# A change to a kernel

A Trainium2 kernel in raw Bass. Each change is traced through the code before it is run; then its result is given, and at the end why.

## The inputs

From the reference program:

~~~python
kernel_name = 'mk_gnn_preln_d4_gnn_r8_78c9fd'
~~~

The reference program's inputs, by name, type and shape:

~~~text
x: float32 [6250, 64]
src: int32 [206250]
dst: int32 [206250]
edge_type_16: int32 [206250]
edge_type_32: int32 [206250]
edge_weight: float32 [206250]
L1_gnn_beta: float32 [2]
L2_gnn_weight: float32 [16, 64, 64]
L3_gnn_basis: float32 [30, 64, 64]
L3_gnn_coeff: float32 [32, 30]
L3_gnn_self_weight: float32 [64, 64]
L3_gnn_bias: float32 [64]
~~~

## The kernel

This version passes the check below. Parts that the changes do not touch are left out, as marked.

~~~python
import concourse.bass as bass
from concourse import mybir
from contextlib import ExitStack
F32 = mybir.dt.float32
BF16 = mybir.dt.bfloat16
I32 = mybir.dt.int32
ALU = mybir.AluOpType
ACT = mybir.ActivationFunctionType
AX = mybir.AxisListType.X
P = 128
# ... lines 11 to 20 stand in the diff
RANGE = 40.0
class Plan:
    def __init__(self, nodes, edges, rel_a, rel_b, bases):
        self.nodes, self.edges = nodes, edges
        self.rel_a, self.rel_b, self.bases = rel_a, rel_b, bases
        self.blocks = -(-nodes // P)
        self.last = nodes - (self.blocks - 1) * P
        self.lanes, self.cols = P, -(-edges // P)
        self.full, self.rest = edges // self.cols, edges % self.cols
# ... lines 30 to 33 left out
            ends.append(min(ends[-1] + 12, self.stages))
        self.ends = sorted(set(ends))
# ... lines 36 to 46 stand in the diff
        self.rnd, self.slot = rnd, slot
        self.two, self.three, self.six = slot % 2, slot % 3, slot % PIPE
        self.g = rnd * ring + slot
def gnn_program(nc, x, src, dst, type_a, type_b, weight, beta, w_a, basis, coeff, w_self, bias, out):
    pl = Plan(x.shape[0], src.shape[0], w_a.shape[0], coeff.shape[0], basis.shape[0])
    NB, LANES, COLS, NI, NG = pl.blocks, pl.lanes, pl.cols, pl.items, pl.groups
    CH = pl.stage
    FULL = NB - 1 if pl.last < P else NB
    def scratch(name, shape, dt=F32):
# ... lines 56 to 61 left out
    ctx = ExitStack()
    with ctx:
        def sb(name, shape, dt=F32):
            return ctx.enter_context(nc.sbuf_tensor(name, shape, dt))
# ... lines 66 to 75 stand in the diff
        def zcol(k, dt=F32):
            return Z[0:LANES, k * COLS:(k + 1) * COLS].bitcast(dt) if dt != F32 else Z[0:LANES, k * COLS:(k + 1) * COLS]
# ... lines 78 to 84 left out
        typ_b = weights[0:LANES, 0:COLS].bitcast(I32)
        o = COLS + 2 * PC * P
# ... lines 87 to 92 stand in the diff
        basis_sb = pd[0:pl.bases, 0:D * D].bitcast(F32)
        relw_sb = pd[0:pl.rel_b, D * D:2 * D * D].bitcast(F32)
        o = 0
        x_sb = Z[:, o:o + NB * D].rearrange("p (b f) -> p b f", f=D)
# ... lines 97 to 102 left out
        sq = Z[:, o:o + NB * D].rearrange("p (b f) -> p b f", f=D)
        o += NB * ROW
        rows = Z[:, o:o + RING * ITEMS * ROW].rearrange("p (s j f) -> p s j f", s=RING, j=ITEMS)
        o += RING * ITEMS * ROW
# ... lines 107 to 119 stand in the diff
        ident = sb("ident", [P, P])
# ... lines 121 to 138 stand in the diff
        guard = sb("guard", [P, 1])
        node_no = sb("node_no", [P, 2])
# ... lines 141 to 147 stand in the diff
        pen_t = sb("pen_t", [P, 3, ITEMS * P], BF16)
        score = sb("score", [P, 3, ITEMS])
# ... lines 150 to 159 stand in the diff
        out_sum = sb("out_sum", [P, NB])
        col_a = sb("col_a", [P, NB])
        col_b = sb("col_b", [P, NB])
        col_c = sb("col_c", [P, NB])
# ... lines 164 to 176 stand in the diff
        iota_made, consts_made = sem("iota_made"), sem("consts_made")
        relw_made, relw_kept, relw_stored = sem("relw_made"), sem("relw_kept"), sem("relw_stored")
        pads_made, pads_stored = sem("pads_made"), sem("pads_stored")
        counted, offsets_made, first_made, first_col_made = sem("counted"), sem("offsets_made"), sem("first_made"), sem("first_col_made")
        first_col_kept, reached_made, block_made = sem("first_col_kept"), sem("reached_made"), sem("block_made")
        blocks_ready = sem("blocks_ready")
# ... lines 183 to 190 left out
        high_made, piece_made, piece_used, out_summed = sem("high_made"), sem("piece_made"), sem("piece_used"), sem("out_summed")
# ... lines 192 to 195 left out
        dve_asks_act, act_answers = sem("dve_asks_act"), sem("act_answers")
# ... lines 197 to 203 stand in the diff
        chunk_made = [sem(f"chunk_made{k}") for k in range(4)]
        chunk_kept = [sem(f"chunk_kept{k}") for k in range(4)]
# ... lines 206 to 208 left out
        gathered = [sem(f"gathered{s}") for s in range(RING)]
# ... lines 210 to 218 stand in the diff
        class Pass:
            def __init__(self, kind, every, gather, own, column=0, table=None):
                self.kind, self.column, self.table = kind, column, table
                self.every = every * NG
                self.gather = gather * NG
# ... lines 224 to 269 stand in the diff
        ON_DVE = [(), (1,)]
# ... lines 271 to 276 left out
        def copy_piece(eng, copy, k, at, c):
            slot = at.slot * PER[k] + c
# ... lines 279 to 285 stand in the diff
            for s in chunk_stored:
                sp.sem_inc(s, 1)
            for s in chunk_kept:
                sp.sem_inc(s, 2)
            whole = pl.full * COLS
# ... lines 291 to 297 stand in the diff
                sp.dma_start(wgt_c[pl.full:P, pl.rest:COLS], weight[0:COLS - pl.rest].unsqueeze(0)).then_inc(loaded_w, 16)
            sp.dma_start(basis_sb, basis.rearrange("b i o -> b (i o)")).then_inc(loaded_basis, 16)
            sp.dma_start(coeff_t[:, :], coeff.rearrange("r b -> b r"), allow_slow_non_contiguous=True).then_inc(loaded_basis, 16)
            sp.dma_start(bias_sb[:, :], bias.unsqueeze(0).to_broadcast([P, D])).then_inc(loaded_small, 16)
# ... lines 302 to 382 left out
        def _(act):
# ... lines 384 to 397 left out
            def work(ps_):
                e, own = ps_.every, ps_.own
# ... lines 400 to 405 left out
                def penalty(at):
                    nc.scalar.activation(pen_t[:, at.three, :], p_t[:, at.two, 0:ITEMS * P], ACT.Identity,
                                         bias=neg_big[:, 0:1], scale=BIG).then_inc(pen_made, 1)
                def exponentials(at):
                    act.wait_ge(shift_made, done(own + at.g))
                    act.wait_ge(msg_made, done(ps_.gather + at.g - 2))
# ... lines 412 to 419 stand in the diff
                    nc.scalar.copy(score_b[:, at.two, :], score[:, at.three, :]).then_inc(scored_b, 1)
                def hot_widened(at):
                    act.wait_ge(summed, done(e + at.g - 2))
                    nc.scalar.copy(hot_f[:, at.two, :, :], hot[:, at.six, :, :]).then_inc(hot_f_made, 1)
                steps = []
# ... lines 425 to 465 left out
            root(col_a[:, :])
            build(1)
# ... lines 468 to 474 stand in the diff
            def link(ins):
                steps[0] += 1
                ins.then_inc(dve_step, 1)
                dve.wait_ge(dve_step, steps[0])
# ... lines 479 to 491 left out
            v.engine_nop().then_inc(tails_made, 1)
            dve.wait_ge(iota_made, 2)
            v.tensor_scalar(ident[:, :], iota[:, 0:P], lane[:, 0:1], None, ALU.is_equal)
            v.tensor_scalar(ident_b[:, :], iota[:, 0:P], lane[:, 0:1], None, ALU.is_equal)
# ... lines 496 to 505 stand in the diff
            dve.wait_ge(extremes_turned, 1)
            link(v.reduce_max(spread_of[:, 0:2], p_max[0:1, 0:2 * P].rearrange("p (k l) -> p k l", k=2), AX))
# ... lines 508 to 562 left out
            with dve.Fori(0, NB) as b:
                v.tensor_scalar(hot_c, bin_c, iota[0:LANES, bass.ds(b, 1)], None, ALU.is_equal, ALU.add,
                                accum_out=lane_bin[0:LANES, bass.ds(b, 1)]).then_inc(dve_step, 1)
                dve.wait_ge(dve_step, linked(b, 1, 1))
# ... lines 567 to 587 stand in the diff
                cut = slice(start * 2 * CH, end * 2 * CH)
                with dve.Fori(0, NB) as b:
                    run_from = bin_from[0:LANES, bass.ds(b, 1)]
                    v.tensor_scalar(hot_c[:, cut], bin_c[:, cut], iota[0:LANES, bass.ds(b, 1)], None, ALU.is_equal).then_inc(dve_step, 1)
# ... lines 592 to 606 left out
                link(v.tensor_scalar(tmp_i[:, cut], tmp_i[:, cut], 7, None, ALU.arith_shift_right))
# ... lines 608 to 613 stand in the diff
            link(v.tensor_copy(low_c, tmp_i))
# ... lines 615 to 628 left out
            def bc(col, n=D):
                return col.unsqueeze(2).to_broadcast([P, NB, n])
# ... lines 631 to 640 left out
            def agnn_table(k):
# ... lines 642 to 648 left out
                for part in range(3):
                    link(v.tensor_copy(unit3[:, part, :, :], unit[:, :, :]))
                    if part < 2:
# ... lines 652 to 658 stand in the diff
                def items(a, at):
                    return a[:, bass.ds(at.g * ITEMS, ITEMS)]
# ... lines 661 to 668 stand in the diff
                                        nodes, ALU.is_equal).then_inc(hot_f_direct, 1)
                def multiply(at):
                    dve.wait_ge(gathered[at.slot], (ps_.gathers(at) + 1) * (16 * ITEMS))
                    dve.wait_ge(dst_rows, done(ps_.own + at.g))
                    v.tensor_tensor(prod[:, at.two, :, :], rows[:, at.slot, :, 0:D], p_row[:, at.two, :, :],
                                    ALU.mult).then_inc(multiplied, 1)
                def dot_products(at):
                    dve.wait_ge(multiplied, done(ps_.own + at.g))
                    v.reduce_sum(dot[:, at.two, :], prod[:, at.two, :, :], AX).then_inc(dotted, 1)
                def scores(at):
                    dve.wait_ge(dotted, done(ps_.own + at.g))
# ... lines 680 to 696 stand in the diff
                def messages(at):
                    if ps_.softmax:
                        dve.wait_ge(exp_made, done(own + at.g))
                        factor, mass = expd[:, at.two, :], expd[:, at.two, :]
                    else:
                        dve.wait_ge(gathered[at.slot], (ps_.gathers(at) + 1) * (16 * ITEMS))
                        dve.wait_ge(summed, done(e + at.g - 2))
                        factor, mass = items(pdf[:, :, 3], at), items(pdf[:, :, 2], at)
# ... lines 705 to 727 stand in the diff
                    four = h_parts[:, two, :].rearrange("p (q f) -> p q f", f=D)
# ... lines 729 to 754 left out
            ask(v.engine_nop())
# ... lines 756 to 768 stand in the diff
                agnn_table(k)
# ... lines 770 to 773 left out
                link(v.scalar_tensor_tensor(out=h_sb[:, :, :], in0=acc[:, :, 0:D], scalar=0.0, in1=bc(col_a[:, :]),
                                            op0=ALU.max, op1=ALU.mult))
# ... lines 776 to 794 stand in the diff
                pe.sem_inc(s, CREDIT)
            mm = nc.tensor.matmul
            pe.wait_ge(consts_made, 1)
            pe.wait_ge(extremes_made, 1)
            for k in range(2):
                last = mm(p_max[0:1, k * P:(k + 1) * P], extremes[:, k:k + 1], ident[:, :], start=True, stop=True)
# ... lines 801 to 803 left out
            is_wide = nc.values_load_multi_w_load_instructions(
                wide[0:1, 0:1], engines=[pe.engine], min_val=0, max_val=1,
                skip_runtime_bounds_check_because="the result of a comparison")[1][0]
# ... lines 807 to 822 left out
            mm(p_cnt[:, 64:64 + NB], ones[0:LANES, :], lane_bin[0:LANES, :], start=True, stop=True).then_inc(offsets_made, 1)
# ... lines 824 to 842 stand in the diff
                    pe.wait_ge(hot_made, done(own + at.g))
                    for j in range(ITEMS):
# ... lines 845 to 856 stand in the diff
                    mm(p_v[:, at.two, 0:ITEMS * P], ident_b[:, :], pen_t[:, at.three, :], start=True, stop=False)
                    for j in range(ITEMS):
                        last = mm(p_v[:, at.two, j * P:(j + 1) * P], score_b[:, at.two, j:j + 1].to_broadcast([P, P]),
                                  ident_b[:, :], start=False, stop=j == ITEMS - 1)
                    last.then_inc(spread, 1)
# ... lines 862 to 893 stand in the diff
                    pe.wait_ge(blk_split, done(k * NB + at.g))
                    for q in range(2):
                        last = nc.tensor.transpose(p_turn[:, at.slot, q * P:(q + 1) * P], h_parts[:, at.slot, q * P:(q + 1) * P], ident_b[:, :])
                    last.then_inc(blk_turned, 1)
                def product(to, at, col, n):
                    for part, q in enumerate((0, 0, 1)):
                        last = mm(to, ht[:, at.slot, q * P:(q + 1) * P], w_parts[:, part, col:col + n],
                                  start=part == 0, stop=part == 2)
                    return last
                def products(at):
                    pe.wait_ge(ht_kept, done(k * NB + at.g))
                    if k == 1:
                        pe.wait_ge(self_added, done(at.g - 1))
                        product(p_sum[:, 0:D], at, WCOLS - D, D).then_inc(self_made, 1)
                    for c in range(PER[k]):
# ... lines 909 to 914 stand in the diff
                pe.wait_ge(units_made, k + 1)
# ... lines 916 to 921 left out
def kernel(x, src, dst, edge_type_16, edge_type_32, edge_weight, L1_gnn_beta, L2_gnn_weight,
# ... lines 923 to 926 left out
    given = dict(x=x, src=src, dst=dst, type_a=edge_type_16, type_b=edge_type_32, weight=edge_weight,
# ... lines 928 to 939 left out
~~~

## The check

Each version is built for the chip and then run in the instruction-level simulator with its race detector on. The run must end, and the outputs must be finite and agree with the reference within bounds. A version can fail by a data race, a semaphore race, a deadlock, NaN or inf, wrong values, a read of memory that it has not written, or a refusal by the build. The simulator fills memory that was never written with NaN and refuses most reads of bytes that still belong to an earlier tile. The race detector takes semaphore waits and drains, with what follows from them, as order. Queue order serves between TensorE's matmuls and transposes, except in the row-tile case below; on another engine it does not order a compute instruction's write after an earlier compute instruction's read, whatever the distance. It also counts as data races, when nothing orders them, two engines on one PSUM bank and 32-partition quadrant, reads included; two matmuls from different row tiles of one tiling mode into one bank and quadrant; and two Pool instructions in which different Q7 cores both read or both write the same 16 partitions, the cores being counted from each operand's start partition. A wait on an engine's compute instruction covers its earlier compute instructions. Most reads of SBUF or PSUM bytes last written under another tensor's name are refused, padding included.

## Change 1, to the kernel above

~~~diff
--- before.py
+++ after.py
@@ -11,10 +11,12 @@
 ITEMS = 3
 RING = 12
 PIPE = 6
+PART = 6
 CREDIT = 16
 D = 64
 ROW = D + 1
 FIELDS = 6
+PER_BANK = 7
 BIG = float(2 ** 100)
 LN_EPS = 1e-5
 NORM_EPS = 1e-12
@@ -36,11 +38,12 @@
         assert self.ends[0] > 1
         self.piece = max(c for c in range(1, 7) if self.cols % c == 0)
         slots = self.lanes * self.cols
-        most = (slots + self.blocks * (ITEMS * P - 1)) // (ITEMS * P)
-        self.groups = most
+        most = (slots + self.blocks * (P - 1)) // P
+        self.groups = -(-most // ITEMS)
         self.items = self.groups * ITEMS
-        self.ratio, self.shift = -(-2048 // ITEMS), 11
-        assert all(n * self.ratio >> self.shift == n // ITEMS for n in range(slots // P + ITEMS + 2))
+        self.banks = -(-self.blocks // PER_BANK)
+        assert self.blocks == self.banks * PER_BANK and self.banks < 8
+        assert all((b * 37) >> 8 == b // PER_BANK for b in range(self.blocks))
         assert self.last < P, "a row behind the last node serves the padding"
 class At:
     def __init__(self, rnd, slot, ring=RING):
@@ -66,10 +69,10 @@
         def sem(name):
             return ctx.enter_context(nc.semaphore(name))
         WCOLS = (pl.rel_a + pl.rel_b + 1) * D
-        ZW = max(8 * COLS, 2 * NB * D + NB * ROW + (RING + 2) * ITEMS * ROW + max(PIPE * ITEMS * P // 2, NB * D),
+        ZW = max(8 * COLS, 2 * NB * D + NB * ROW + (RING + 2) * ITEMS * ROW + PIPE * ITEMS * P // 2,
                  2 * NB * D + WCOLS)
         Z = sb("Z", [P, ZW])
-        pay_d = sb("pay_d", [P, max(COLS * (FIELDS + 1), NB * ROW + max(3 * NB * D // 2, 8 * 512))], I32)
+        pay_d = sb("pay_d", [P, max(COLS * (FIELDS + 1), NB * ROW + max(5 * NB * D // 2, 8 * 512))], I32)
         PC = pl.piece
         weights = sb("weights", [P, max(3 * WCOLS // 2, COLS + 2 * PC * (P + NB))])
         pd = sb("pd", [P, max(NI * FIELDS, 2 * D * D)], I32)
@@ -87,6 +90,7 @@
         low_hot = weights[0:LANES, COLS:o].rearrange("p (s c n) -> p s c n", s=2, c=PC)
         high_exp = weights[0:LANES, o:o + 2 * PC * NB].rearrange("p (s c n) -> p s c n", s=2, c=PC)
         low_c, high_c = hot_c, bin_c
+        item_tmp = Z[:, 6 * COLS:6 * COLS + NI]
         slot_d = sb("slot_d", [P, 2, CH, FIELDS + 1], I32)
         pdi = pd[:, 0:NI * FIELDS].rearrange("p (n f) -> p n f", f=FIELDS)
         pdf = pd[:, 0:NI * FIELDS].bitcast(F32).rearrange("p (n f) -> p n f", f=FIELDS)
@@ -107,13 +111,14 @@
         msg = Z[:, o:o + 2 * ITEMS * ROW].rearrange("p (s j f) -> p s j f", s=2, j=ITEMS)
         o += 2 * ITEMS * ROW
         hot = Z[:, o:o + PIPE * ITEMS * P // 2].bitcast(BF16).rearrange("p (s j n) -> p s j n", s=PIPE, j=ITEMS)
-        unit = Z[:, o:o + NB * D].rearrange("p (b f) -> p b f", f=D)
         acc = pay_d[:, 0:NB * ROW].bitcast(F32).rearrange("p (b f) -> p b f", f=ROW)
         unit3 = pay_d[:, NB * ROW:NB * ROW + 3 * NB * D // 2].bitcast(BF16).rearrange("p (k b f) -> p k b f", k=3, f=D)
+        unit = pay_d[:, NB * (ROW + 3 * D // 2):NB * (ROW + 5 * D // 2)].bitcast(F32).rearrange("p (b f) -> p b f", f=D)
         stg = pay_d[:, NB * ROW:NB * ROW + 8 * 512].bitcast(F32).rearrange("p (s c) -> p s c", s=8)
         w_f32 = Z[:, 2 * NB * D:2 * NB * D + WCOLS]
         w_parts = weights[:, 0:3 * WCOLS // 2].bitcast(BF16).rearrange("p (k c) -> p k c", k=3)
-        WIDE = max(512, NG)
+        WIDE = 512
+        CHUNKS = -(-NI // WIDE)
         iota = sb("iota", [P, WIDE])
         iota_b = sb("iota_b", [P, P], BF16)
         lane = sb("lane", [P, 1])
@@ -121,18 +126,18 @@
         ident_b = sb("ident_b", [P, P], BF16)
         before = sb("before", [P, P])
         ones = sb("ones", [P, P])
+        ones_b = sb("ones_b", [P, P], BF16)
+        zeros = sb("zeros", [P, P])
         neg_big = sb("neg_big", [P, 1])
         coeff_t = sb("coeff_t", [pl.bases, pl.rel_b])
         bias_sb = sb("bias_sb", [P, D])
         beta_sb = sb("beta_sb", [P, 2])
         lane_bin = sb("lane_bin", [P, NB])
-        bin_groups = sb("bin_groups", [P, NB])
-        bin_groups_i = sb("bin_groups_i", [P, NB], I32)
+        bin_items = sb("bin_items", [P, NB])
+        bin_items_i = sb("bin_items_i", [P, NB], I32)
         bin_first = sb("bin_first", [P, NB])
-        bin_zero = sb("bin_zero", [P, NB])
         bin_from = sb("bin_from", [P, NB])
-        first_col = sb("first_col", [NB, 1])
-        reached = sb("reached", [NB, NG])
+        first_col = sb("first_col", [NB, CHUNKS])
         extremes = sb("extremes", [P, 2])
         spread_of = sb("spread_of", [1, 3])
         wide = sb("wide", [1, 1], I32)
@@ -141,7 +146,10 @@
         cand = sb("cand", [P, P])
         node_max = sb("node_max", [P, P])
         block_max = sb("block_max", [P, 1])
-        block_d = sb("block_d", [1, NG], I32)
+        item_rows = sb("item_rows", [33, NI], I32)
+        block_of, place_of = item_rows[0:1, :], item_rows[32:33, :]
+        blocks, places = (block_of, NB - 1), (place_of, (pl.banks - 1) * 512 + (PER_BANK - 1) * ROW)
+        fresh = sb("fresh", [P, NI])
         idx = sb("idx", [P, RING, ITEMS], I32)
         hot_f = sb("hot_f", [P, 2, ITEMS, P])
         hot_t = sb("hot_t", [P, PIPE, ITEMS, P], BF16)
@@ -150,10 +158,12 @@
         score_b = sb("score_b", [P, 2, ITEMS], BF16)
         prod = sb("prod", [P, 2, ITEMS, D])
         dot = sb("dot", [P, 2, ITEMS])
-        gmax = sb("gmax", [P, 2])
-        new_max = sb("new_max", [P, 2], BF16)
-        rise = sb("rise", [P, 3])
-        keep = sb("keep", [P, PIPE])
+        gmax = sb("gmax", [P, 2, ITEMS])
+        run = sb("run", [P, RING * ITEMS])
+        new_max = sb("new_max", [P, 2, ITEMS], BF16)
+        rise = sb("rise", [P, 3, ITEMS])
+        keep = sb("keep", [P, PIPE, ITEMS])
+        reached = hot_t[0:NB, :, :, :].rearrange("p s j n -> p (s j n)")
         shifted = sb("shifted", [P, 2, ITEMS])
         expd = sb("expd", [P, 2, ITEMS])
         run_max = sb("run_max", [P, NB])
@@ -164,13 +174,17 @@
         h_parts = sb("h_parts", [P, 2, 4 * D], BF16)
         h_rest = sb("h_rest", [P, 2, D])
         ht = sb("ht", [P, 2, 2 * P], BF16)
-        pbig = ctx.enter_context(nc.psum_tensor("pbig", [P, 4, 512], F32))
+        ps = ctx.enter_context(nc.psum_tensor("ps", [P, 8, 512], F32))
+        pbig, prow, p_max, p_sum = ps[:, 0:4, :], ps[:, 4:6, :], ps[:, 6, :], ps[:, 7, :]
         p_v = pbig[:, 2:4, :]
         p_t = pbig[:, 0:2, 0:256].bitcast(BF16)
-        prow = ctx.enter_context(nc.psum_tensor("prow", [P, 2, 512], F32))
         p_row = prow[:, :, 0:ITEMS * D].rearrange("p s (j f) -> p s j f", j=ITEMS)
-        p_max = ctx.enter_context(nc.psum_tensor("p_max", [P, 512], F32))
-        p_sum = ctx.enter_context(nc.psum_tensor("p_sum", [P, 512], F32))
+        p_items = p_sum.rearrange("p (s c) -> p s c", s=2)
+        node_sums = ps[:, 0:pl.banks, :].rearrange("p a c -> p (a c)")
+        sums_7 = ps[:, 0:pl.banks, 0:PER_BANK * ROW].rearrange("p a (b f) -> p a b f", f=ROW)
+        block_ps = pbig.rearrange("p a c -> p (a c)")
+        def by_bank(a):
+            return a.rearrange("p (a b) f -> p a b f", b=PER_BANK)
         p_cnt, p_col, p_turn = prow[:, 0, :], prow[:, 1, :], prow[:, :, 0:P].bitcast(BF16)
         loaded_dst, loaded_src, loaded_w, loaded_types = sem("loaded_dst"), sem("loaded_src"), sem("loaded_w"), sem("loaded_types")
         loaded_basis, loaded_small = sem("loaded_basis"), sem("loaded_small")
@@ -197,7 +211,7 @@
         table_made, table_stored = sem("table_made"), sem("table_stored")
         units_made, sums_cleared = sem("units_made"), sem("sums_cleared")
         weights_loaded, weights_split = sem("weights_loaded"), sem("weights_split")
-        out_made, out_stored = sem("out_made"), sem("out_stored")
+        out_made, out_stored, ones_set, sums_closed = sem("out_made"), sem("out_stored"), sem("ones_set"), sem("sums_closed")
         blk_high, blk_less, blk_mid, blk_split = sem("blk_high"), sem("blk_less"), sem("blk_mid"), sem("blk_split")
         blk_turned, ht_kept = sem("blk_turned"), sem("ht_kept")
         self_made, self_added = sem("self_made"), sem("self_added")
@@ -210,9 +224,9 @@
         hot_made, turned, hot_t_made, pen_made = sem("hot_made"), sem("turned"), sem("hot_t_made"), sem("pen_made")
         hot_f_made, hot_f_direct = sem("hot_f_made"), sem("hot_f_direct")
         dst_rows, multiplied, dotted, scored, scored_b = sem("dst_rows"), sem("multiplied"), sem("dotted"), sem("scored"), sem("scored_b")
-        spread, group_max, max_made, risen, max_kept = sem("spread"), sem("group_max"), sem("max_made"), sem("risen"), sem("max_kept")
+        spread, group_max, max_made, risen, max_kept, scanned = sem("spread"), sem("group_max"), sem("max_made"), sem("risen"), sem("max_kept"), sem("scanned")
         keep_made, edge_max, shift_made, exp_made = sem("keep_made"), sem("edge_max"), sem("shift_made"), sem("exp_made")
-        msg_made, summed, added = sem("msg_made"), sem("summed"), sem("added")
+        msg_made, summed, added, part_added = sem("msg_made"), sem("summed"), sem("added"), sem("part_added")
         def done(n):
             return n + 1 + CREDIT
         EDGE, AGNN, PLAIN = "edge", "agnn", "plain"
@@ -224,46 +238,46 @@
                 self.nth = gather
                 self.own = own * NG
                 self.softmax, self.scaled = kind == AGNN, kind != PLAIN
-                self.block, self.local = block_d, pdf[:, :, 1]
+                self.local = pdf[:, :, 1]
             def gathers(self, at):
                 return self.nth * -(-(NG - at.slot) // RING) + at.rnd
         p_edge = Pass(EDGE, 0, 0, 0, 0, tables[0])
         p_agnn = [Pass(AGNN, 1, 1, 0, 0, tables[1]), Pass(AGNN, 2, 2, 1, 0, tables[2])]
         p_plain = [Pass(PLAIN, 3, 3, 1, 4, table_a), Pass(PLAIN, 4, 4, 2, 5, table_b)]
-        def run_pass(eng, steps, blocks=None, wanted=(0, 0), count=NG, ring=RING):
+        def run_pass(eng, steps, table=None, wanted=0, count=NG, ring=RING):
             low, high = min(o for o, _ in steps), max(o for o, _ in steps)
             first = -low
             rounds = (count - high - first) // ring
             def read(start, n):
                 return nc.values_load_multi_w_load_instructions(
-                    blocks[0:1, bass.ds(start, n)], engines=[eng.engine], min_val=0, max_val=NB - 1,
-                    skip_runtime_bounds_check_because="a count of bins, less one")[1]
+                    table[0][:, bass.ds(start * ITEMS, n * ITEMS)], engines=[eng.engine], min_val=0, max_val=table[1],
+                    skip_runtime_bounds_check_because="a block's number or its place in PSUM")[1]
             def edge(turns):
-                base = max(turns.start + wanted[0], 0)
-                n = min(turns.stop - 1 + wanted[1], count - 1) - base + 1
-                known = read(base, n) if blocks is not None and n > 0 else ()
+                base = max(turns.start + wanted, 0)
+                n = min(turns.stop - 1 + wanted, count - 1) - base + 1
+                known = read(base, n) if table is not None and n > 0 else ()
                 for i in turns:
                     for off, step in steps:
                         g = i + off
                         if 0 <= g < count:
                             at = At(g // ring, g % ring, ring)
-                            if base <= g < base + len(known):
-                                at.block = known[g - base]
+                            if table is not None and off == wanted:
+                                at.known = known[(g - base) * ITEMS:(g - base + 1) * ITEMS]
                             step(at)
             edge(range(-high, first))
             with eng.Fori(0, rounds) as t:
-                if blocks is not None:
-                    known = read(t * ring + (first + wanted[0]), ring + wanted[1] - wanted[0])
                 for k in range(ring):
+                    if table is not None and k % PART == 0:
+                        known = read(t * ring + (first + k + wanted), PART)
                     for off, step in steps:
                         g = first + k + off
                         at = At(t + g // ring, g % ring, ring)
-                        if blocks is not None and wanted[0] <= off <= wanted[1]:
-                            at.block = known[k + off - wanted[0]]
+                        if table is not None and off == wanted:
+                            at.known = known[k % PART * ITEMS:(k % PART + 1) * ITEMS]
                         step(at)
             rest = range(first + ring * rounds, count - low)
-            for i in range(0, len(rest), ring):
-                edge(rest[i:i + ring])
+            for i in range(0, len(rest), PART):
+                edge(rest[i:i + PART])
         PER = [pl.rel_a * D // 512, pl.rel_b * D // 512]
         CB = [[0] * PER[0], [NB * (c < PER[0]) for c in range(PER[1])]]
         BANKS = [4 // PER[0], 4 // PER[1]]
@@ -279,7 +293,8 @@
             eng.wait_ge(chunk_made[c], done(CB[k][c] + at.g))
             eng.wait_ge(chunk_stored[slot], (stores_before(k, slot) + at.rnd) * 16 + 1)
             copy(stg[:, slot, :], pbig[:, bank(k, at, c), :]).then_inc(chunk_kept[c], 1)
-        EACH = 16 * (1 + (pl.rest > 0))
+        LANE_CUTS = [c for c in ((0, pl.full // 16 * 16), (pl.full // 16 * 16, pl.full)) if c[0] < c[1]]
+        EACH = 16 * (len(LANE_CUTS) + (pl.rest > 0))
         block = ctx.enter_context(nc.Block())
         @block.sync
         def _(sp):
@@ -291,7 +306,9 @@
             sp.wait_ge(tails_made, 1)
             for to, given, loaded in ((wgt_c, weight, loaded_w), (dst_c, dst, loaded_dst), (src_c, src, loaded_src),
                                       (typ_c, type_a, loaded_types), (typ_b, type_b, loaded_types)):
-                sp.dma_start(to[0:pl.full, :], given[0:whole].rearrange("(p c) -> p c", c=COLS)).then_inc(loaded, 16)
+                laned = given[0:whole].rearrange("(p c) -> p c", c=COLS)
+                for start, end in LANE_CUTS:
+                    sp.dma_start(to[start:end, :], laned[start:end, :]).then_inc(loaded, 16)
                 if pl.rest:
                     sp.dma_start(to[pl.full:P, 0:pl.rest], given[whole:].unsqueeze(0)).then_inc(loaded, 16)
             if pl.rest:
@@ -412,8 +429,7 @@
                     nc.scalar.activation(expd[:, at.two, :], shifted[:, at.two, :], ACT.Exp).then_inc(exp_made, 1)
                 def factors(at):
                     act.wait_ge(risen, done(own + at.g))
-                    nc.scalar.activation(keep[:, at.six:at.six + 1], rise[:, at.three:at.three + 1], ACT.Exp,
-                                         scale=-1.0).then_inc(keep_made, 1)
+                    nc.scalar.activation(keep[:, at.six, :], rise[:, at.three, :], ACT.Exp).then_inc(keep_made, 1)
                 def scores_rounded(at):
                     act.wait_ge(spread, done(own + at.g - 2))
                     act.wait_ge(scored, done(own + at.g))
@@ -468,7 +484,7 @@
             work(p_plain[1])
         @block.vector
         def _(dve):
-            for s in (hot_made, hot_f_direct, multiplied, dotted, scored, group_max, max_made, risen, max_kept,
+            for s in (hot_made, hot_f_direct, multiplied, dotted, scored, group_max, max_made, risen, max_kept, scanned,
                       shift_made, msg_made, added, blk_high, blk_less, blk_mid, blk_split, self_added):
                 dve.sem_inc(s, CREDIT)
             steps = [0]
@@ -496,10 +512,11 @@
             v.tensor_scalar(before[:, :], iota[:, 0:P], lane[:, 0:1], None, ALU.is_gt)
             v.tensor_copy(iota_b[:, :], iota[:, 0:P])
             v.memset(ones[:, :], 1.0)
-            v.memset(bin_zero[:, :], 0.0)
+            v.memset(ones_b[:, :], 1.0)
+            v.memset(zeros[:, :], 0.0)
             link(v.memset(neg_big[:, :], -BIG))
             v.memset(lane_bin[:, :], 0.0).then_inc(consts_made, 1)
-            dve.wait_ge(loaded_w, 16 * (1 + 2 * (pl.rest > 0)))
+            dve.wait_ge(loaded_w, EACH + 16 * (pl.rest > 0))
             link(v.tensor_scalar(tmp_c, wgt_c, -1.0, None, ALU.mult))
             v.reduce_max(extremes[:, 0:1], wgt_c, AX)
             v.reduce_max(extremes[:, 1:2], tmp_c, AX).then_inc(extremes_made, 1)
@@ -567,21 +584,14 @@
             steps[0] += NB
             v.engine_nop().then_inc(counted, 1)
             dve.wait_ge(offsets_made, 1)
-            link(v.tensor_scalar(bin_groups_i[:, :], p_cnt[:, 64:64 + NB], float(P - 1), None, ALU.add))
-            link(v.tensor_scalar(bin_groups_i[:, :], bin_groups_i[:, :], 7, None, ALU.arith_shift_right))
-            link(v.tensor_scalar(bin_groups_i[:, :], bin_groups_i[:, :], float(ITEMS - 1), float(pl.ratio), ALU.add, ALU.mult))
-            link(v.tensor_scalar(bin_groups_i[:, :], bin_groups_i[:, :], pl.shift, None, ALU.arith_shift_right))
-            link(v.tensor_copy(bin_groups[:, :], bin_groups_i[:, :]))
-            link(v.tensor_tensor_scan(bin_first[:, :], bin_groups[:, :], bin_zero[:, :], 0.0, ALU.add, ALU.add))
-            link(v.tensor_tensor(bin_first[:, :], bin_first[:, :], bin_groups[:, :], ALU.subtract))
+            link(v.tensor_scalar(bin_items_i[:, :], p_cnt[:, 64:64 + NB], float(P - 1), None, ALU.add))
+            link(v.tensor_scalar(bin_items_i[:, :], bin_items_i[:, :], 7, None, ALU.arith_shift_right))
+            link(v.tensor_copy(bin_items[:, :], bin_items_i[:, :]))
+            link(v.tensor_tensor_scan(bin_first[:, :], bin_items[:, :], zeros[:, 0:NB], 0.0, ALU.add, ALU.add))
+            link(v.tensor_tensor(bin_first[:, :], bin_first[:, :], bin_items[:, :], ALU.subtract))
             v.engine_nop().then_inc(first_made, 1)
-            link(v.tensor_scalar(bin_from[:, :], bin_first[:, :], float(ITEMS * P), -1.0, ALU.mult, ALU.add))
+            link(v.tensor_scalar(bin_from[:, :], bin_first[:, :], float(P), -1.0, ALU.mult, ALU.add))
             link(v.tensor_tensor(bin_from[0:LANES, :], bin_from[0:LANES, :], p_cnt[0:LANES, 0:NB], ALU.add))
-            dve.wait_ge(first_col_made, 1)
-            link(v.tensor_copy(first_col[:, :], p_col[0:NB, 0:1]))
-            v.tensor_scalar(reached[:, :], iota[0:NB, 0:NG], first_col[:, 0:1], None, ALU.is_ge).then_inc(reached_made, 1)
-            dve.wait_ge(block_made, 1)
-            v.tensor_scalar(block_d[:, :], pbig[0:1, :, :].rearrange("p b c -> p (b c)")[:, 0:NG], -1.0, None, ALU.add).then_inc(blocks_ready, 1)
             link(v.memset(pos_c, 0.0))
             dve.wait_ge(loaded_types, 2 * EACH)
             for start, end in zip([0] + pl.ends, pl.ends):
@@ -608,6 +618,24 @@
                 link(v.scalar_tensor_tensor(out=payd[:, cut, FIELDS], in0=run_i[:, cut], scalar=float(NI), in1=tmp_i[:, cut],
                                             op0=ALU.mult, op1=ALU.add))
                 v.engine_nop().then_inc(pay_ready, 1)
+            dve.wait_ge(first_col_made, 1)
+            for c in range(CHUNKS):
+                link(v.tensor_scalar(first_col[:, c:c + 1], p_col[0:NB, 0:1], float(-c * WIDE), None, ALU.add))
+                n = min(WIDE, NI - c * WIDE)
+                last = v.tensor_scalar(reached[:, c * WIDE:c * WIDE + n], iota[0:NB, 0:n], first_col[:, c:c + 1], None, ALU.is_ge)
+            last.then_inc(reached_made, 1)
+            dve.wait_ge(block_made, 1)
+            link(v.tensor_copy(item_tmp, block_ps[:, 0:NI]))
+            link(v.tensor_tensor(fresh[:, 1:NI], item_tmp[:, 1:NI], item_tmp[:, 0:NI - 1], ALU.not_equal))
+            v.tensor_scalar(block_of, block_ps[0:1, 0:NI], -1.0, None, ALU.add)
+            link(v.tensor_scalar(place_of, block_ps[32:33, 0:NI], -1.0, 37.0, ALU.add, ALU.mult))
+            link(v.tensor_scalar(place_of, place_of, 8, None, ALU.arith_shift_right))
+            link(v.tensor_scalar(place_of, place_of, float(512 - PER_BANK * ROW), float(-ROW), ALU.mult, ALU.add))
+            link(v.scalar_tensor_tensor(out=place_of, in0=block_ps[32:33, 0:NI], scalar=float(ROW), in1=place_of,
+                                        op0=ALU.mult, op1=ALU.add))
+            v.memset(fresh[:, 0:1], -BIG)
+            link(v.tensor_scalar(fresh[:, 1:NI], fresh[:, 1:NI], -BIG, None, ALU.mult))
+            v.engine_nop().then_inc(blocks_ready, 1)
             link(v.tensor_scalar(tmp_i, src_c, 7, None, ALU.arith_shift_right))
             link(v.tensor_copy(high_c, tmp_i))
             link(v.tensor_scalar(tmp_i, src_c, 127, None, ALU.bitwise_and))
@@ -652,7 +680,7 @@
                         link(v.tensor_tensor(unit[:, :, :], unit[:, :, :], unit3[:, part, :, :], ALU.subtract))
                 v.engine_nop().then_inc(units_made, 1)
             def clear_sums():
-                v.memset(run_max[:, :], -BIG)
+                v.memset(run[:, :], -BIG)
                 link(v.memset(acc[:, :, :], 0.0))
             def work(ps_):
                 e, own = ps_.every, ps_.own
@@ -661,8 +689,10 @@
                 def one_hots(at):
                     nodes = items(ps_.local, at).unsqueeze(2).to_broadcast([P, ITEMS, P])
                     if ps_.softmax:
-                        v.tensor_tensor(hot[:, at.six, :, :], iota_b[:, :].unsqueeze(1).to_broadcast([P, ITEMS, P]),
-                                        nodes, ALU.is_equal).then_inc(hot_made, 1)
+                        for j in range(ITEMS):
+                            last = v.tensor_scalar(hot[:, at.six, j, :], iota_b[:, :], ps_.local[:, bass.ds(at.g * ITEMS + j, 1)],
+                                                   None, ALU.is_equal)
+                        last.then_inc(hot_made, 1)
                     else:
                         dve.wait_ge(summed, done(e + at.g - 2))
                         v.tensor_tensor(hot_f[:, at.two, :, :], iota[:, 0:P].unsqueeze(1).to_broadcast([P, ITEMS, P]),
@@ -680,17 +710,30 @@
                     v.tensor_tensor(score[:, at.three, :], dot[:, at.two, :], rows[:, at.slot, :, D], ALU.mult).then_inc(scored, 1)
                 def group_maxima(at):
                     dve.wait_ge(spread, done(own + at.g))
-                    v.reduce_max(gmax[:, at.two:at.two + 1], p_v[:, at.two, 0:ITEMS * P], AX).then_inc(group_max, 1)
+                    v.reduce_max(gmax[:, at.two, :], p_v[:, at.two, 0:ITEMS * P].rearrange("p (j e) -> p j e", j=ITEMS),
+                                 AX).then_inc(group_max, 1)
+                def run_at(at, k):
+                    k = (at.slot * ITEMS + k) % (RING * ITEMS)
+                    return run[:, k:k + 1]
                 def new_maxima(at):
-                    kept, group = run_max[:, bass.ds(at.block, 1)], gmax[:, at.two:at.two + 1]
+                    o = at.slot * ITEMS
                     dve.wait_ge(group_max, done(own + at.g))
-                    v.tensor_tensor(new_max[:, at.two:at.two + 1], kept, group, ALU.max).then_inc(max_made, 1)
-                    v.scalar_tensor_tensor(out=rise[:, at.three:at.three + 1], in0=kept, scalar=group, in1=kept,
-                                           op0=ALU.max, op1=ALU.subtract).then_inc(risen, 1)
+                    v.tensor_tensor_scan(run[:, o:o + ITEMS], items(fresh, at), gmax[:, at.two, :], run_at(at, -1),
+                                         ALU.add, ALU.max).then_inc(scanned, 1)
                 def keep_maxima(at):
-                    kept = run_max[:, bass.ds(at.block, 1)]
-                    dve.wait_ge(risen, done(own + at.g))
-                    v.tensor_tensor(kept, kept, gmax[:, at.two:at.two + 1], ALU.max).then_inc(max_kept, 1)
+                    o = at.slot * ITEMS
+                    dve.wait_ge(scanned, done(own + at.g))
+                    v.tensor_copy(new_max[:, at.two, :], run[:, o:o + ITEMS]).then_inc(max_made, 1)
+                    if at.slot == 0:
+                        v.tensor_tensor(rise[:, at.three, 0:1], run_at(at, -1), run_at(at, 0), ALU.subtract)
+                        v.tensor_tensor(rise[:, at.three, 1:ITEMS], run[:, o:o + ITEMS - 1], run[:, o + 1:o + ITEMS],
+                                        ALU.subtract).then_inc(max_kept, 1)
+                    else:
+                        v.tensor_tensor(rise[:, at.three, :], run[:, o - 1:o + ITEMS - 1], run[:, o:o + ITEMS],
+                                        ALU.subtract).then_inc(max_kept, 1)
+                def rises(at):
+                    dve.wait_ge(max_kept, done(own + at.g))
+                    v.tensor_tensor(rise[:, at.three, :], rise[:, at.three, :], items(fresh, at), ALU.add).then_inc(risen, 1)
                 def less_maxima(at):
                     dve.wait_ge(edge_max, done(own + at.g))
                     v.tensor_tensor(shifted[:, at.two, :], score[:, at.three, :], p_max[:, 0:ITEMS], ALU.subtract).then_inc(shift_made, 1)
@@ -705,23 +748,32 @@
                     v.tensor_copy(msg[:, at.two, :, D], mass)
                     v.tensor_tensor(msg[:, at.two, :, 0:D], rows[:, at.slot, :, 0:D],
                                     factor.unsqueeze(2).to_broadcast([P, ITEMS, D]), ALU.mult).then_inc(msg_made, 1)
-                def sums(at):
-                    b = at.block
-                    dve.wait_ge(summed, done(e + at.g))
-                    if ps_.softmax:
-                        v.scalar_tensor_tensor(out=acc[:, b, :], in0=acc[:, b, :], scalar=keep[:, at.six:at.six + 1],
-                                               in1=p_sum[:, 0:ROW], op0=ALU.mult, op1=ALU.add).then_inc(added, 1)
-                    else:
-                        v.tensor_tensor(acc[:, b, :], acc[:, b, :], p_sum[:, 0:ROW], ALU.add).then_inc(added, 1)
+                def sum_of(j):
+                    def one_sum(at):
+                        if j == 0:
+                            dve.wait_ge(summed, done(e + at.g))
+                            dve.wait_ge(keep_made, done(own + at.g))
+                            dve.wait_ge(added, done(own + at.g - 1))
+                        else:
+                            dve.wait_ge(part_added, (own + at.g) * (ITEMS - 1) + j)
+                        of_block = acc[:, bass.ds(at.known[j], 1), :].rearrange("p b f -> p (b f)")
+                        v.scalar_tensor_tensor(out=of_block, in0=of_block, scalar=keep[:, at.six, j:j + 1],
+                                               in1=p_items[:, at.two, j * ROW:(j + 1) * ROW], op0=ALU.mult,
+                                               op1=ALU.add).then_inc(added if j == ITEMS - 1 else part_added, 1)
+                    return one_sum
                 if ps_.kind == PLAIN:
-                    run_pass(dve, [(1, one_hots), (-1, sums)], ps_.block, (-1, -1))
+                    run_pass(dve, [(1, one_hots)])
                 elif ps_.kind == EDGE:
-                    run_pass(dve, [(1, one_hots), (0, messages), (-1, sums)], ps_.block, (-1, -1))
+                    run_pass(dve, [(1, one_hots), (0, messages)])
                 else:
-                    steps = [(-3, sums), (-1, less_maxima), (3, one_hots), (0, group_maxima), (1, multiply), (0, new_maxima),
-                             (1, dot_products), (0, keep_maxima), (1, scores), (-1, messages)]
-                    run_pass(dve, steps, ps_.block, (-3, 0))
-                dve.wait_ge(added, done(e + NG - 1))
+                    steps = [(-3, sum_of(0)), (-1, less_maxima), (3, one_hots), (-3, sum_of(1)), (0, group_maxima), (1, multiply),
+                             (-3, sum_of(2)), (0, new_maxima), (1, dot_products), (0, keep_maxima), (1, scores), (0, rises),
+                             (-1, messages)]
+                    run_pass(dve, steps, blocks, -3)
+                if ps_.softmax:
+                    dve.wait_ge(added, done(own + NG - 1))
+                else:
+                    dve.wait_ge(sums_closed, own + 1)
             def build(k):
                 def split(at):
                     n, two = k * NB + at.g, at.slot
@@ -756,13 +808,12 @@
             link(v.reciprocal(col_a[:, :], col_a[:, :]))
             v.tensor_tensor(tab_0, h_sb[:, :, :], bc(col_a[:, :]), ALU.mult).then_inc(table_made, 1)
             dve.wait_ge(bins_loaded_d, 16)
-            clear_sums()
             work(p_edge)
-            link(v.tensor_scalar(col_a[:, :], acc[:, :, D], 1e-30, None, ALU.max))
+            link(v.tensor_scalar(by_bank(col_a[:, :].unsqueeze(2)), sums_7[:, :, :, D:ROW], 1e-30, None, ALU.max))
             ask(v.engine_nop())
             link(v.reciprocal(col_a[:, :], col_a[:, :]))
-            link(v.tensor_tensor(acc[:, :, 0:D], acc[:, :, 0:D], bc(col_a[:, :]), ALU.mult))
-            link(v.tensor_tensor(x_sb[:, :, :], x_sb[:, :, :], acc[:, :, 0:D], ALU.add))
+            link(v.tensor_tensor(by_bank(sq), sums_7[:, :, :, 0:D], by_bank(bc(col_a[:, :])), ALU.mult))
+            link(v.tensor_tensor(x_sb[:, :, :], x_sb[:, :, :], sq, ALU.add))
             layer_norm()
             dve.wait_ge(loaded_small, 32)
             for k in range(2):
@@ -776,19 +827,17 @@
             link(v.tensor_tensor(x_sb[:, :, :], x_sb[:, :, :], h_sb[:, :, :], ALU.add))
             layer_norm()
             build(0)
-            v.memset(rows[:, :, :, D], 1.0)
-            clear_sums()
+            v.memset(rows[:, :, :, D], 1.0).then_inc(ones_set, 1)
             work(p_plain[0])
-            link(v.tensor_tensor(x_sb[:, :, :], x_sb[:, :, :], acc[:, :, 0:D], ALU.add))
+            link(v.tensor_tensor(by_bank(x_sb), by_bank(x_sb), sums_7[:, :, :, 0:D], ALU.add))
             layer_norm()
             link(v.tensor_tensor(x_sb[:, :, :], x_sb[:, :, :], bias_sb[:, :].unsqueeze(1).to_broadcast([P, NB, D]), ALU.add))
             build(1)
-            clear_sums()
             work(p_plain[1])
-            link(v.tensor_scalar(col_a[:, :], acc[:, :, D], 1.0, None, ALU.max))
+            link(v.tensor_scalar(by_bank(col_a[:, :].unsqueeze(2)), sums_7[:, :, :, D:ROW], 1.0, None, ALU.max))
             link(v.reciprocal(col_a[:, :], col_a[:, :]))
-            link(v.tensor_tensor(acc[:, :, 0:D], acc[:, :, 0:D], bc(col_a[:, :]), ALU.mult))
-            v.tensor_tensor(x_sb[:, :, :], x_sb[:, :, :], acc[:, :, 0:D], ALU.add).then_inc(out_made, 1)
+            link(v.tensor_tensor(by_bank(sq), sums_7[:, :, :, 0:D], by_bank(bc(col_a[:, :])), ALU.mult))
+            v.tensor_tensor(x_sb[:, :, :], x_sb[:, :, :], sq, ALU.add).then_inc(out_made, 1)
         @block.tensor
         def _(pe):
             for s in (turned, dst_rows, spread, edge_max, summed, blk_turned, self_made, *chunk_made):
@@ -824,19 +873,19 @@
             pe.wait_ge(first_made, 1)
             mm(p_col[0:NB, 0:1], bin_first[0:1, :], ones[0:1, 0:1], start=True, stop=True).then_inc(first_col_made, 1)
             pe.wait_ge(reached_made, 1)
-            for c in range(0, NG, 512):
-                n = min(512, NG - c)
-                last = mm(pbig[0:1, c // 512, 0:n], ones[0:NB, 0:1], reached[:, c:c + n], start=True, stop=True)
+            for c in range(CHUNKS):
+                n = min(WIDE, NI - c * WIDE)
+                last = mm(pbig[:, c, 0:n], ones_b[0:NB, :], reached[:, c * WIDE:c * WIDE + n], start=True, stop=True)
             last.then_inc(block_made, 1)
             pe.sem_inc(piece_used, 2)
-            mm(p_sum[:, 0:NB], ones[:, :], bin_zero[:, :], start=True, stop=False)
+            mm(p_sum[:, 0:NB], ones[:, :], zeros[:, 0:NB], start=True, stop=False)
             def sum_piece(at):
                 pe.wait_ge(piece_made, at.g + 1)
                 for c in range(PC):
                     last = mm(p_sum[:, 0:NB], low_hot[:, at.slot, c, :], high_exp[:, at.slot, c, :], start=False, stop=False)
                 last.then_inc(piece_used, 1)
             run_pass(pe, [(0, sum_piece)], count=COLS // PC, ring=2)
-            mm(p_sum[:, 0:NB], ones[:, :], bin_zero[:, :], start=False, stop=True).then_inc(out_summed, 1)
+            mm(p_sum[:, 0:NB], ones[:, :], zeros[:, 0:NB], start=False, stop=True).then_inc(out_summed, 1)
             def work(ps_):
                 e, own = ps_.every, ps_.own
                 def turned_hots(at):
@@ -845,12 +894,11 @@
                         last = nc.tensor.transpose(p_t[:, at.two, j * P:(j + 1) * P], hot[:, at.six, j, :], ident_b[:, :])
                     last.then_inc(turned, 1)
                 def rows_of_destinations(at):
-                    b = at.block
                     pe.wait_ge(hot_t_made, done(own + at.g))
                     for j in range(ITEMS):
                         for part in range(3):
-                            last = mm(p_row[:, at.two, j, :], hot_t[:, at.six, j, :], unit3[:, part, b, :],
-                                      start=part == 0, stop=part == 2)
+                            of_block = unit3[:, part, bass.ds(at.known[j], 1), :].rearrange("p b f -> p (b f)")
+                            last = mm(p_row[:, at.two, j, :], hot_t[:, at.six, j, :], of_block, start=part == 0, stop=part == 2)
                     last.then_inc(dst_rows, 1)
                 def spread_scores(at):
                     pe.wait_ge(scored_b, done(own + at.g))
@@ -862,32 +910,39 @@
                 def maxima_of_edges(at):
                     pe.wait_ge(max_made, done(own + at.g))
                     for j in range(ITEMS):
-                        last = mm(p_max[:, j:j + 1], hot_t[:, at.six, j, :], new_max[:, at.two:at.two + 1],
+                        last = mm(p_max[:, j:j + 1], hot_t[:, at.six, j, :], new_max[:, at.two, j:j + 1],
                                   start=True, stop=True)
                     last.then_inc(edge_max, 1)
+                def sums_per_item(at):
+                    pe.wait_ge(added, done(own + at.g - 2))
+                    pe.wait_ge(hot_f_made, done(own + at.g))
+                    pe.wait_ge(msg_made, done(ps_.gather + at.g))
+                    for j in range(ITEMS):
+                        last = mm(p_items[:, at.two, j * ROW:(j + 1) * ROW], hot_f[:, at.two, j, :], msg[:, at.two, j, :],
+                                  start=True, stop=True)
+                    last.then_inc(summed, 1)
                 def sums_per_node(at):
-                    pe.wait_ge(added, done(e + at.g - 1))
-                    if ps_.softmax:
-                        pe.wait_ge(hot_f_made, done(own + at.g))
-                    else:
-                        pe.wait_ge(hot_f_direct, done(own + at.g))
+                    pe.wait_ge(hot_f_direct, done(own + at.g))
                     if ps_.scaled:
                         pe.wait_ge(msg_made, done(ps_.gather + at.g))
                     else:
                         pe.wait_ge(gathered[at.slot], (ps_.gathers(at) + 1) * (16 * ITEMS))
                     for j in range(ITEMS):
-                        if ps_.scaled:
-                            given = msg[:, at.two, j, :]
-                        else:
-                            given = rows[:, at.slot, j, :]
-                        last = mm(p_sum[:, 0:given.shape[1]], hot_f[:, at.two, j, :], given,
-                                  start=j == 0, stop=j == ITEMS - 1)
+                        given = msg[:, at.two, j, :] if ps_.scaled else rows[:, at.slot, j, :]
+                        last = mm(node_sums[:, bass.ds(at.known[j], ROW)], hot_f[:, at.two, j, :], given, start=False, stop=False)
                     last.then_inc(summed, 1)
                 if ps_.softmax:
                     run_pass(pe, [(-1, maxima_of_edges), (0, spread_scores), (1, rows_of_destinations),
-                                  (-2, sums_per_node), (2, turned_hots)], ps_.block, (1, 1))
+                                  (-2, sums_per_item), (2, turned_hots)], blocks, 1)
                 else:
-                    run_pass(pe, [(0, sums_per_node)])
+                    if ps_.kind == PLAIN:
+                        pe.wait_ge(ones_set, 1)
+                    for a in range(pl.banks):
+                        mm(ps[:, a, :], zeros[0:1, :], iota[0:1, :], start=True, stop=False)
+                    run_pass(pe, [(0, sums_per_node)], places, 0)
+                    for a in range(pl.banks):
+                        last = mm(ps[:, a, :], zeros[0:1, :], iota[0:1, :], start=False, stop=True)
+                    last.then_inc(sums_closed, 1)
             def build(k):
                 first_col_of = (0, pl.rel_a * D)[k]
                 def turn_blocks(at):
@@ -909,6 +964,8 @@
                         pe.wait_ge(chunk_kept[c], CB[k][c] + at.g + 3 - BANKS[k])
                         product(pbig[:, bank(k, at, c), :], at, first_col_of + c * 512, 512).then_inc(chunk_made[c], 1)
                 run_pass(pe, [(1, turn_blocks), (0, products)], count=NB, ring=2)
+                for c in range(PER[k]):
+                    pe.wait_ge(chunk_kept[c], CB[k][c] + NB + 2)
             pe.wait_ge(blocks_ready, 1)
             work(p_edge)
             for k in range(2):
~~~

### Trace

1. Hunks in order.
   - Constants: adds `PART = 6`, `PER_BANK = 7`. `Plan`: blocks are padded per item, with `banks` and asserts.
   - `Z`, `pay_d`: `unit` moves from `Z` to `pay_d`. `item_tmp` is a view of `Z`.
   - New SBUF: `ones_b`, `zeros`, `bin_items`, `item_rows` [33, NI], `fresh`, `run`. `gmax`, `new_max`, `rise`, `keep` become per item. `reached` becomes a view of `hot_t`.
   - PSUM: one tensor `ps` of 8 banks. `p_items` is two halves of bank 7; `node_sums` and `sums_7` cover banks 0 to `banks`-1.
   - Semaphores: `ones_set`, `sums_closed`, `scanned`, `part_added`.
   - `run_pass` reads ITEMS values per group, PART groups at a time. Loads are split by `LANE_CUTS`.
   - ACT: `factors` per item. DVE: constants, bin offsets, block tables, scan-based maxima, `sum_of(j)`, a new end-of-pass wait, epilogues from PSUM.
   - PE: block table, per-item sums, in-PSUM node sums, end-of-build waits.

2. Plan. With `(b * 37) >> 8`, b = 6 gives 222>>8 = 0, b = 7 gives 259>>8 = 1, b = 48 gives 1776>>8 = 6. The largest place is `(banks-1)*512 + 6*65`; a slice ends at 390+65 = 455, under 512, so no matmul crosses a bank. `place_of` computes q*(512-455) - 65 + 65*(b+1) = 57q + 65b; b = 7 gives 57+455 = 512. Correct.

3. Block tables. `first_col` is read by `reached` after a `link`. `reached` lives under `hot_t`, the same tensor, so names agree. PE reads it after `reached_made`; ACT writes `hot_t` only in a later AGNN pass, behind PE work that follows `blocks_ready`. `item_tmp`, `fresh` and `place_of` are linked before reuse. `block_of` is not linked, but the later `link`s wait on newer DVE instructions, which cover it before `blocks_ready`. What else occupies `Z` from 6*COLS stands in left-out lines; no verdict is put on that.

4. Loads. `EACH` is 16 times the lane cuts plus the rest. For weights there is one further padding DMA, so `EACH + 16 * (pl.rest > 0)` is the full total. Waiting for the total is safe, as the Trainium skill's DMA page asks for the full increment.

5. Is bank 7 overwritten while DVE still reads it at the start of `work(p_edge)`? PE opens `for a in range(pl.banks)` with `self.banks < 8`, so banks 0 to 6 at most. `p_sum`, still needed for `out_sum`, is bank 7. Banks 0 to 6 have had their table reads before `blocks_ready`. Closed.

6. Zeroing. `mm(ps[:, a, :], zeros[0:1, :], iota[0:1, :], start=True, stop=False)` writes 512 columns on 128 partitions with zeros, setting all bits. Later matmuls with `start=False` add, which agrees with the PSUM page of the Trainium skill. One PE writer, one row tile for the full-height sums; the K=1 matmuls start at partition 0 and precede or follow in queue order. Operands are finite: `iota` and `zeros` are written before.

7. Running maximum. Slot 0 scans into `run[:, 0:3]` from `run_at(at, -1)` = column 35; slot 11 writes 33 to 35. `fresh` is -BIG on a block's first item and 0 elsewhere, so the scan restarts there. `rise` = old - new + fresh, so exp is 0 on a restart. `keep_maxima` waits for `scanned`; `rises` waits for `max_kept`, which covers the unwaited first `tensor_tensor` at slot 0.
   `rise` slot reuse at g+3: `sum_of(0)` for g runs first in DVE turn g+3 and waits for `keep_made` of g. Closed. `new_max` at g+2 follows `edge_max` of g+1. Closed.

8. `p_items` halves. PE writes group g after `added` of g-2, `hot_f_made` of g and `msg_made` of g. DVE reads group g-1 in turn g+2, at offset -3, while `messages` of g is in turn g+1. From `added` and `msg_made` alone, PE may write one half of bank 7 while DVE reads the other half. The PSUM page says the bank and quadrant matter, not the address.
   Does another wait order them? `hot_f_made` of g comes from ACT. If ACT's `hot_widened` of g follows its `scores_rounded` of g+3, that wait covers DVE `scores` of g+3, which stands after `sum_of(2)` of g-1. If it follows only `scores_rounded` of g+2, nothing covers it. The ACT step list is left out. A strong possibility of a bank conflict, not settled.

9. `sum_of`. For j = 1 and 2 of group 0 with own 0: `part_added` targets 1 and 2; increments by j = 0 and j = 1 reach 1 and 2. For g the targets are 2g+1 and 2g+2. In the second AGNN pass own = NG and the count is already 2*NG. Consistent. `added` starts at CREDIT; the group g target for g-1 is g + CREDIT. Consistent.

10. End-of-pass wait. DVE has:
    `dve.wait_ge(sums_closed, own + 1)`
    with `e, own = ps_.every, ps_.own`. PE has, once per non-softmax pass, `last.then_inc(sums_closed, 1)`. No initial credit for `sums_closed` appears in the changed DVE or PE lists.
    What is `own`? `Pass.__init__` sets `self.own = own * NG`.
    - `p_edge`: own 0, wait for 1; PE gives 1. Passes.
    - `p_plain[0] = Pass(PLAIN, 3, 3, 1, ...)`: own = NG, wait for NG+1. PE has given 2 by the end of this pass.
    - `p_plain[1]`: own = 2*NG, wait for 2*NG+1; PE total 3.

    NG is `-(-most // ITEMS)` groups of 3 items, and `most` is at least about 127/128 of an item per block plus the edges. With RING = 12 and several blocks, NG exceeds 1, so NG+1 exceeds 2.

11. Can PE raise the count later? After `work(p_plain[0])` PE goes to `build(1)`, whose `turn_blocks` waits for `blk_split` at `k * NB + at.g`. That split belongs to DVE's `build(1)`, after the wait of step 10. PE therefore waits on DVE and DVE on PE. Even if PE ran on, the total is 3. The hang is certain on every schedule that gets there.

12. Remaining places. `ones_set` is raised once before `work(p_plain[0])`; PLAIN passes wait for 1, and `sums_per_node` reads the ones column after it. The end-of-build waits ask for `chunk_kept` at `CB + NB + 2`: credit 2 plus NB copies in this build. Met. The epilogues take one PSUM tensor input each, `sums_7`, with an SBUF partner in the `tensor_tensor` calls. Legal.

13. Weighing. Step 10 gives a certain hang at the end of the first plain pass: `sums_closed` reaches 2 and NG+1 is asked. Step 8 is a possible bank conflict that would be met earlier, in the first AGNN pass, but depends on ACT's unseen order. The certain fault ranks above it. The forecast is that the run stops in a deadlock, with a data race on bank 7 as the second choice.

Verdict before the run: it deadlocks (chance of passing: 2 in 100).

### Result

The version failed with a data race.

~~~text
PsumBankConflict: PSUM bank conflict (core 0): PE WRITE(ps) and the earlier DVE READ(ps) both use PSUM bank 7, partitions 0-31, and nothing orders them: the earlier instruction is DVE instruction #4100 and engine PE is only synchronized with DVE instructions through #4094.
Prior Instruction I-4838 : DVE TensorScalarPtr out=[dt.float32@pay_d_set:R[DVE_tmp_4836][[11284, 128], [1, 65]]] in=[dt.float32@pay_d_set:R[DVE_tmp_4836][[11284, 128], [1, 65]], dt.float32@keep_set+1:[[18, 128], [1, 1]], dt.float32@ps_set+3649:[[4096, 128], [1, 65]]] op0=AluOpType.mult reverse0=False op1=AluOpType.add reverse1=False apply_transpose=False is_tensor_scalar_addr=False is_scalar_tensor_tensor=True is_tensor_tensor_scan=False negate_second_output=False  update:S[part_added]++1
Current Instruction I-10497 :  PE Matmult wait:S[msg_made]>=R[PE_tmp_10494] out=[dt.float32@ps_set+3840:[[4096, 128], [1, 65]]] in=[dt.float32@Z_set+11992:[[13339, 128], [1, 65]], dt.float32@hot_f_set+384:[[768, 128], [1, 128]]] start_tensor_calc=True stop_tensor_calc=True tile_size=(128, 128) tile_position=(0, 0) 
~~~

## Trying a fix

Step 8 found this conflict: offset 3649 is DVE's `sum_of(1)` read in half 0 of bank 7, 3840 is PE's `sums_per_item` write in half 1. PE must wait for `added` of g-1. Step 10's unreachable `sums_closed` target, NG+1, needs a count of passes.

~~~diff
--- before.py
+++ after.py
@@ -774,5 +774,5 @@
                     dve.wait_ge(added, done(own + NG - 1))
                 else:
-                    dve.wait_ge(sums_closed, own + 1)
+                    dve.wait_ge(sums_closed, own // NG + 1)
             def build(k):
                 def split(at):
@@ -915,5 +915,5 @@
                     last.then_inc(edge_max, 1)
                 def sums_per_item(at):
-                    pe.wait_ge(added, done(own + at.g - 2))
+                    pe.wait_ge(added, done(own + at.g - 1))
                     pe.wait_ge(hot_f_made, done(own + at.g))
                     pe.wait_ge(msg_made, done(ps_.gather + at.g))
~~~

All DVE reads of bank 7 for g-1 now precede PE's writes for g. No cycle appears: before `sum_of(2)`, DVE needs `edge_max`, `spread` and `dst_rows`, which PE issues ahead of `sums_per_item` in that turn. The `sums_closed` targets become 1, 2 and 3, matching PE's increments. The left-out ACT and Pool waits, and later passes not yet run, remain the risk. Chance of passing: 82 in 100.

The patched version passed the check.

The run confirms that the two edits together pass the check; neither was tested alone, and the patched version was not run on a chip. The patch cures the conflict at its source. It gives up the overlap of PE's writes for g with DVE's reads for g-1, for which the two halves of `p_items` were made. Moving one half to another bank is no easy alternative, since the AGNN passes use banks 0 to 6 too.

## Why change 1 failed

The deciding rule is the check's, stated by the message and by the Trainium skill's PSUM page: two engines conflict by bank and quadrant, not by address.

Before the change, `pe.wait_ge(added, done(e + at.g - 1))` in `sums_per_node` kept PE's writes for g behind DVE's reads of the same bank for g-1.

A chip would be harmed when the accesses overlap: the PSUM page measures collisions even at disjoint columns, with colliding reads returning wrong data. This kernel on a chip: not run.

The trace in hindsight. Step 13 went wrong. Step 8 had the pair, the bank and the turns right, but step 13 set it below a hang in a later pass because it "depends on ACT's unseen order". The AGNN passes precede `work(p_plain[0])`, and the diff itself relaxes the `added` wait from g-1 to g-2. Of PE's other printed waits before `sums_per_item` of g, those on `max_made` of g+1 and `scored_b` of g+2 also reach only DVE turn g+1. Protection was thus assumed possible through ACT's left-out order alone, with no printed line giving it. That order is still not printed; the message settles the point, since PE was synchronized with DVE only through instruction #4094 and the read is #4100.

Steps 10 and 11 describe a real second fault, which the race hid by stopping the run first. `self.blocks` is a multiple of 7, so `most` is at least 7 and NG at least 3; the wait after the first plain pass asks for at least 4 against 2. The patched version removes it with `own // NG + 1`, giving 1, 2 and 3 for the three passes. No run showed the hang by itself.

Step 11's "certain on every schedule that gets there" stands; ranking it first does not.

To carry over. When double-buffering splits one PSUM bank between two engines and relaxes a wait between them, check their accesses against each other by bank and quadrant. The run stops at the first fault it meets, so a pair that no wait orders in an earlier pass is reported before a certain hang in a later one.
